# A change to a kernel

A Trainium2 kernel in raw Bass. Each change is traced through the code before it is run; then its result is given, and at the end why.

## The inputs

From the reference program:

~~~python
kernel_name = 'mk_perceiver_d1_seqx_r8_60ffd0'
~~~

The reference program's inputs, by name, type and shape:

~~~text
x: float32 [1, 128, 512]
ctx_4096: float32 [1, 2048, 512]
L0_xattn_Wq: float32 [1536, 512]
L0_xattn_Wk: float32 [384, 512]
L0_xattn_Wv: float32 [384, 512]
L0_xattn_Wo: float32 [512, 1536]
L0_attn_W_in: float32 [2048, 512]
L0_attn_conv_w: float32 [1024, 4]
L0_attn_conv_b: float32 [1024]
L0_attn_Wx: float32 [64, 1024]
L0_attn_dt_ln_w: float32 [32]
L0_attn_b_ln_w: float32 [16]
L0_attn_c_ln_w: float32 [16]
L0_attn_Wdt: float32 [1024, 32]
L0_attn_dt_bias: float32 [1024]
L0_attn_A: float32 [1024, 16]
L0_attn_D_param: float32 [1024]
L0_attn_W_out: float32 [512, 1024]
L0_ffn_gate_w: int32 [512, 1792]
L0_ffn_gate_z: int32 [4, 1792]
L0_ffn_gate_s: float32 [4, 1792]
L0_ffn_up_w: int32 [512, 1792]
L0_ffn_up_z: int32 [4, 1792]
L0_ffn_up_s: float32 [4, 1792]
L0_ffn_down_w: int32 [1792, 512]
L0_ffn_down_z: int32 [14, 512]
L0_ffn_down_s: float32 [14, 512]
~~~

## The kernel

This version passes the check below. Parts that the changes do not touch are left out, as marked.

~~~python
from contextlib import ExitStack
import concourse.bass as bass
from concourse import mybir
F32 = mybir.dt.float32
F32R = mybir.dt.float32r
I32 = mybir.dt.int32
ALU = mybir.AluOpType
ACT = mybir.ActivationFunctionType
AX_X = mybir.AxisListType.X
P = 128
T = 128
D = 512
KD = D // P
CTX = 2048
S = CTX + T
KV, G, HD = 4, 4, 96
HK = HD + 1
VW = HD + 2
CH = 256
NCH = 1 + CTX // CH
KT = S // P
NT = KV * KT
LAG = 3
DI = 1024
DT = DI // P
N = 16
R = 32
TAPS = 4
I = 1792
IT = I // P
GI = 4
ZC = 448
SCALE = float(HD) ** -0.5
LN_EPS = 1e-5
RMS_EPS = 1e-6
def chunk_cols(j):
    return (CTX, CTX + T) if j == 0 else ((j - 1) * CH, j * CH)
def build(nc, A, out):
    with ExitStack() as ctx:
        count = [0]
        def sem(name):
            return ctx.enter_context(nc.semaphore(name))
        def bank(name):
            return ctx.enter_context(nc.psum_tensor(name, [P, 512], F32))
        def at(offset, name, shape, dt=F32):
            with ExitStack() as hold:
                if offset:
                    count[0] += 1
                    hold.enter_context(nc.sbuf_tensor(f"skip{count[0]}", [P, offset // 4], F32))
                return hold.enter_context(nc.sbuf_tensor(name, shape, dt))
        class Row:
            def __init__(self, start):
                self.at = start
            def put(self, name, shape, dt=F32):
                n = 4
                for s in shape[1:]:
                    n *= s
                t = at(self.at, name, shape, dt)
                self.at += (n + 31) // 32 * 32
                return t
# ... lines 61 to 75 left out
        ident_r = fixed.put("ident_r", [P, P], F32R)
        zs = fixed.at
        x_nT = at(zs, "x_nT", [P, KD, T])
        s_b = [at(zs + 2048 * i, f"s_b{i}", [P, D]) for i in range(2)]
        k_at = zs + 4096
        keys = Row(k_at)
        KH = keys.put("KH", [HK, KV, S], F32R)
        kl_at = keys.at
        KL = keys.put("KL", [HK, KV, S], F32R)
        vh_at = keys.at
        VH = keys.put("VH", [P, KV, KT, VW], F32R)
        vl_at = keys.at
        VL = keys.put("VL", [P, KV, KT, VW], F32R)
        q_at = keys.at
        QH = keys.put("QH", [HK, KV, G * T], F32R)
        QL = keys.put("QL", [HK, KV, G * T], F32R)
        r_at = keys.at
        z_b = [at(q_at + 8192 * i, f"z_b{i}", [P, D], I32) for i in range(2)]
        proj = Row(r_at)
        WKH, WKL, WVH, WVL = [proj.put(n, [P, KD, KV * HD], F32R) for n in ("WKH", "WKL", "WVH", "WVL")]
        HH = [proj.put(f"HH{i}", [P, KD, CH], F32R) for i in range(2)]
        HL = [proj.put(f"HL{i}", [P, KD, CH], F32R) for i in range(2)]
# ... lines 98 to 100 left out
        PR = [att.put(f"PR{i}", [P, G * T]) for i in range(3)]
        PH = [att.put(f"PH{i}", [P, G * T], F32R) for i in range(4)]
        PL = [att.put(f"PL{i}", [P, G * T], F32R) for i in range(4)]
        WO = [att.put(f"WO{i}", [HD, G, D]) for i in range(2)]
# ... lines 105 to 112 left out
        w_dt = at(k_at + tail + 2048, "w_dt", [R + 1, DI])
        w_dn = at(vh_at, "w_dn", [P, IT - 1, D])
        w_dnx = at(kl_at + tail, "w_dnx", [P, 1, D])
        w_inu = at(vl_at, "w_inu", [P, KD, DI])
        w_ing = at(r_at, "w_ing", [P, KD, DI])
        mam = Row(r_at + 2048)
        B_b = mam.put("B_b", [P, N, T])
        C_b = mam.put("C_b", [P, N, T])
# ... lines 121 to 127 left out
        dBu = [at(o, f"dBu{i}", [P, N, T]) for i, o in enumerate((vl_at, vl_at + 8192, q_at + 10240))]
        du = at(vl_at + 16384, "du", [P, DT, T])
        g_s = at(vl_at + 20480, "g_s", [P, DT, T])
        g_raw = at(q_at + 4096, "g_raw", [P, DT, T])
        x_T = x_n[:, :].rearrange("p (k t) -> p k t", k=KD)
        small = Row(q_at + 2048)
        sp = small.put("sp", [P, R + 2 * N])
# ... lines 135 to 145 left out
        banks = [bank(f"bank{i}") for i in range(8)]
        aux = [[banks[4], banks[5]], [banks[6], banks[7]]]
        names = (
            "x_in wk_in wv_in wo_in0 wo_in1 wout_in winu_in wing_in wx_in par_in ctx_in0 ctx_in1 wq_in0 wq_in1 "
            "z_in0 z_in1 wgate_in wup_in wdn_in out_done "
            "consts pads stat_ok rstd_ok xn_ok wk_split wv_split ctx_split wraw_free wq_free raw_free "
            "kv_filled kv_high kv_free aux_filled0 aux_filled1 aux_free0 aux_free1 q_high xT_copy xT_high tail_low "
            "proj_done q_ok max_ok negmax_ok s_filled exp_ok ph_ok pl_pool pl_dve pv_ok head_done o_raw_ok recip_ok on_ok bc_last ident_ok "
            "o_proj x1_ok deq_sub deq_pool deq_dve x2T_tr x2T_ok u_filled g_filled uraw_ok conv_a conv_ok sil_a u_ok graw_ok gsil_a gs_ok "
            "ssm_filled sp_ok ss_ok rms_ok spn_ok tr_filled dtbc_ok bc_low delta_filled dl_a delta_ok du_ok "
            "bb_filled bb_ok zero_ok dA_ok dBu_ok scan_ok yc_ok y_filled y1_ok y2_ok y2_used mo_filled x2_ok x3T_tr x3T_ok "
            "gu_filled fs_a h_part h_ok gu_free down_filled fin_ok act_seq dve_seq"
        ).split()
        q = {n: sem(n) for n in names}
# ... lines 160 to 163 left out
        def add_aux(item):
            aux_items.append(item)
# ... lines 166 to 190 left out
        def aux_of(item):
            i = aux_index[item]
            return i % 2, i // 2
        def piece(kind, g, c):
            if kind == "down":
                return w_dn[:, g, :] if g < IT - 1 else w_dnx[:, 0, :]
            return (w_gate if kind == "gate" else w_up)[:, g, c * ZC:(c + 1) * ZC]
        units = [u for h in range(KV) for u in units_of(h)]
        owner = [h for h in range(KV) for _ in units_of(h)]
        def scaled(u):
            kinds = [units[i][0] == "down" for i in range(u + 1)]
            if kinds[-1]:
                return q["deq_dve"], sum(kinds)
            return q["deq_pool"], len(kinds) - sum(kinds)
        def deq_at(s):
            h, t = s // KT, s % KT
            return int(1 <= h < KV and 5 <= t < 5 + len(units_of(h - 1)))
        def low_part(s):
            if s % 6 == 2:
                return q["pl_dve"], s // 6 + 1
            return q["pl_pool"], s + 1 - (s + 3) // 6
        block = ctx.enter_context(nc.Block())
        @block.sync
        def _(sp_q):
            def load(dst, src, s):
                sp_q.dma_start(dst, src).then_inc(q[s], 16)
            load(x_res[:], A["x"], "x_in")
            load(w_raw[0][:], A["wk"], "wk_in")
# ... lines 219 to 222 left out
            for j in range(1, NCH):
                if nq < KV:
                    if nq < 2:
                        sp_q.wait_ge(q["wraw_free"], nq + 1)
                    else:
                        sp_q.wait_ge(q["wq_free"], nq - 1)
                    load(w_raw[nq % 2][:], A["wq"][:, :, nq * G * HD:(nq + 1) * G * HD], f"wq_in{nq % 2}")
                    nq += 1
                if j + 2 < NCH:
                    sp_q.wait_ge(q["raw_free"], j)
                    load(c_raw[(j + 1) % 2][:], A["ctx"][:, :, (j + 1) * CH:(j + 2) * CH], f"ctx_in{(j + 1) % 2}")
            load(conv_w[:], A["conv_w"], "par_in")
# ... lines 235 to 239 left out
            load(ln_w[R + N:R + 2 * N, :], A["ln_c"], "par_in")
            sp_q.wait_ge(q["proj_done"], 1)
            load(WO[0][:], A["wo"][:, 0:G, :], "wo_in0")
            load(WO[1][:], A["wo"][:, G:2 * G, :], "wo_in1")
            load(w_out[:], A["w_out"], "wout_in")
            unit = 0
            for h in range(KV):
                sp_q.wait_ge(q["head_done"], h + 1)
                if h == KV - 1:
                    load(w_ing[:], A["w_in"][:, :, DI:2 * DI], "wing_in")
                    load(w_x[:], A["w_x"], "wx_in")
                    load(w_dt[0:R, :], A["w_dt"], "wx_in")
                    load(w_dt[R:R + 1, :], A["dt_bias"], "wx_in")
                load(w_gate[:, h, :].bitcast(I32), A["gate_w"][:, h, :], "wgate_in")
                load(w_up[:, h, :].bitcast(I32), A["up_w"][:, h, :], "wup_in")
                lo, hi = down_tiles(h)
                load(w_dn[:, lo:min(hi, IT - 1), :].bitcast(I32), A["down_w"][:, lo:min(hi, IT - 1), :], "wdn_in")
                if hi == IT:
                    load(w_dnx[:].bitcast(I32), A["down_w"][:, IT - 1:IT, :], "wdn_in")
                if h == KV - 2:
                    load(w_inu[:], A["w_in"][:, :, 0:DI], "winu_in")
                for kind, g, c in units_of(h):
                    if unit >= 2:
                        sp_q.wait_ge(*scaled(unit - 2))
                    z, s = A[kind + "_z"], A[kind + "_s"]
                    n = D if kind == "down" else ZC
                    cols = slice(c * n, (c + 1) * n)
                    load(z_b[unit % 2][:, 0:n], z[g:g + 1, cols].to_broadcast([P, n]), f"z_in{unit % 2}")
                    load(s_b[unit % 2][:, 0:n], s[g:g + 1, cols].to_broadcast([P, n]), f"z_in{unit % 2}")
                    unit += 1
                if h + 2 < KV:
                    sp_q.wait_ge(q["o_proj"], h + 1)
                    load(WO[h % 2][:], A["wo"][:, (h + 2) * G:(h + 3) * G, :], f"wo_in{h % 2}")
            sp_q.wait_ge(q["fin_ok"], 1)
            sp_q.dma_start(out, y_out[:]).then_inc(q["out_done"], 16)
            sp_q.wait_ge(q["out_done"], 16)
        @block.gpsimd
        def _(pool):
            pool.memset(ident[:], 0.0).then_inc(q["zero_ok"], 1)
            pool.memset(eps[:, 0:1], LN_EPS)
            pool.memset(eps[:, 1:2], RMS_EPS)
            pool.memset(neg_max[:], 0.0)
            pool.memset(ones_row[:], 1.0)
            pool.wait_ge(q["zero_ok"], 1)
            pool.affine_select(out=ident[:], in_=ident[:], compare_op=ALU.not_equal, fill=1.0, base=0,
                               pattern=[[-1, P]], channel_multiplier=1).then_inc(q["consts"], 1)
            for j in range(1, NCH):
                b = (j - 1) % 2
                pool.wait_ge(q[f"ctx_in{b}"], 16 * ((j - 1) // 2 + 1))
                if j >= 2:
                    pool.wait_ge(q["kv_filled"], kv_items_upto(j - 2))
                pool.tensor_scalar(HH[j % 2][:], c_raw[b][:], 1.0, None, ALU.mult).then_inc(q["ctx_split"], 1)
                pool.wait_ge(q["ctx_split"], 2 * j - 1)
                pool.tensor_tensor(HL[j % 2][:], c_raw[b][:], HH[j % 2][:].bitcast(F32),
                                   ALU.subtract).then_inc(q["ctx_split"], 1)
                pool.wait_ge(q["ctx_split"], 2 * j)
                pool.sem_inc(q["raw_free"], 1)
                if j == 1:
                    for m, (cells, value) in enumerate(((KH[HD:HK, :, :], 1.0), (KL[HD:HK, :, :], 0.0),
                                                        (QL[HD:HK, :, :], 0.0), (VH[:, :, :, HD:VW], 1.0),
                                                        (VL[:, :, :, HD:VW], 0.0))):
                        pool.memset(cells.bitcast(F32), value).then_inc(q["pads"], 1)
                        pool.wait_ge(q["pads"], m + 1)
            unit = 0
            def scale_unit():
                nonlocal unit
                kind, g, c = units[unit]
                if kind != "down":
                    pool.wait_ge(q["deq_sub"], unit + 1)
                    w = piece(kind, g, c)
                    pool.tensor_tensor(w, w, s_b[unit % 2][:, 0:ZC], ALU.mult).then_inc(q["deq_pool"], 1)
                unit += 1
            for s in range(NT):
                if s % 6 != 2:
                    pool.wait_ge(q["ph_ok"], s + 1)
                    if s >= 4:
                        pool.wait_ge(q["pv_ok"], s - 3)
                    pool.tensor_tensor(PL[s % 4][:], PR[s % 3][:], PH[s % 4][:].bitcast(F32),
                                       ALU.subtract).then_inc(q["pl_pool"], 1)
                for _ in range(deq_at(s)):
                    scale_unit()
            while unit < len(units):
                scale_unit()
            pool.wait_ge(q["delta_ok"], 2)
            for b in range(2):
                last = pool.memset(dA[b][:, :, 0:1], 0.0)
            last.then_inc(q["zero_ok"], 1)
            pool.wait_ge(q["bb_ok"], 4)
            pool.wait_ge(q["du_ok"], 1)
            for i in range(DT):
                if i >= 3:
                    pool.wait_ge(q["y_filled"], i - 2)
                pool.tensor_tensor(dBu[i % 3][:], B_b[:], du[:, i:i + 1, :].to_broadcast([P, N, T]),
                                   ALU.mult).then_inc(q["dBu_ok"], 1)
        @block.scalar
        def _(act):
            def rstd(src, dst, e, scale=1.0):
                act.activation(dst, src, ACT.Ln, bias=e, scale=scale).then_inc(q["act_seq"], 1)
                seq[0] += 1
                act.wait_ge(q["act_seq"], seq[0])
                return act.activation(dst, dst, ACT.Exp, scale=-0.5)
            seq = [0]
            def chain(ins):
                ins.then_inc(q["act_seq"], 1)
                seq[0] += 1
                act.wait_ge(q["act_seq"], seq[0])
# ... lines 346 to 349 left out
            def evac_aux(item):
                pair, k = aux_of(item)
                act.wait_ge(aux_filled[pair], k + 1)
                src = aux[pair][0]
                if item[0] == "xT":
                    v = src[:, :].rearrange("p (k t) -> p k t", k=KD)
                    act.activation(x_nT[:], v, ACT.Copy).then_inc(q["xT_copy"], 1)
                    act.activation(HH[0][:, :, 0:T], v, ACT.Copy).then_inc(q["xT_high"], 1)
                elif item[0] == "q":
                    act.activation(QH[0:HD, item[1], :], src[0:HD, :], ACT.Copy).then_inc(q["q_high"], 1)
                elif item[0] == "nm":
                    act.activation(QH[HD:HK, item[1], :], src[HD:HK, :], ACT.Copy).then_inc(aux_free[pair], 1)
# ... lines 362 to 402 left out
            rstd(stats[:, 7:8], norm[:, 0:1], eps[:, 0:1]).then_inc(q["rstd_ok"], 1)
            act.wait_ge(q["x2T_tr"], 1)
            act.activation(x_T, banks[4][:, :].rearrange("p (k t) -> p k t", k=KD), ACT.Copy).then_inc(q["x2T_ok"], 1)
            def sigmoid(dst, src):
                chain(act.activation(dst, src, ACT.Exp, scale=-1.0))
                chain(act.activation(dst, dst, ACT.Ln, bias=1.0))
                return act.activation(dst, dst, ACT.Exp, scale=-1.0)
            act.wait_ge(q["par_in"], 16 * 7)
            for half in range(2):
                tiles = range(4 * half, 4 * half + 4)
                act.wait_ge(q["u_filled"], half + 1)
                chain(act.activation(u_raw[:, 4 * half:4 * half + 4, :],
                                     banks[half][:, :].rearrange("p (i t) -> p i t", i=4), ACT.Copy))
                for i in tiles:
                    last = act.activation(u_c[:, i, :], u_raw[:, i, :], ACT.Identity,
                                          bias=conv_b[:, i:i + 1], scale=conv_w[:, i, TAPS - 1:TAPS])
                last.then_inc(q["conv_a"], 1)
            for half in range(2):
                sl = slice(4 * half, 4 * half + 4)
                act.wait_ge(q["conv_ok"], 4 * (half + 1))
                sigmoid(sig[:, sl, :], u_c[:, sl, :]).then_inc(q["sil_a"], 1)
            act.wait_ge(q["ssm_filled"], 1)
            act.activation(sp[:], banks[4][:, 0:R + 2 * N], ACT.Copy).then_inc(q["sp_ok"], 1)
            act.wait_ge(q["ss_ok"], 1)
            chain(act.activation(norm[:, 2:3], norm[:, 2:3], ACT.Ln, bias=eps[:, 1:2], scale=1.0 / R))
            chain(act.activation(norm[:, 3:5], norm[:, 3:5], ACT.Ln, bias=eps[:, 1:2], scale=1.0 / N))
            act.activation(norm[:, 2:5], norm[:, 2:5], ACT.Exp, scale=-0.5).then_inc(q["rms_ok"], 1)
            act.wait_ge(q["tr_filled"], 1)
            act.activation(dt_t[0:R, :], banks[5][0:R, 0:T], ACT.Copy, scale=ln_w[0:R, :]).then_inc(q["dtbc_ok"], 1)
            for dst in (bc_t, bc_h):
                act.activation(dst[R:R + 2 * N, :], banks[5][R:R + 2 * N, 0:T], ACT.Copy,
                               scale=ln_w[R:R + 2 * N, :]).then_inc(q["dtbc_ok"], 1)
            for half in range(2):
                sl = slice(4 * half, 4 * half + 4)
                act.wait_ge(q["delta_filled"], half + 1)
                z = banks[6 + half][:, :].rearrange("p (i t) -> p i t", i=4)
                chain(act.activation(sig[:, sl, :], z, ACT.Abs))
                chain(act.activation(sig[:, sl, :], sig[:, sl, :], ACT.Exp, scale=-1.0))
                act.activation(sig[:, sl, :], sig[:, sl, :], ACT.Ln, bias=1.0).then_inc(q["dl_a"], 1)
            for k in range(8):
                act.wait_ge(q["bb_filled"], k + 1)
                dst = (B_b if k < 4 else C_b)[:, 4 * (k % 4):4 * (k % 4) + 4, :]
                src = banks[(0, 1, 4, 5)[k % 4]][:, :].rearrange("p (i t) -> p i t", i=4)
                act.activation(dst, src, ACT.Copy).then_inc(q["bb_ok"], 1)
            act.wait_ge(q["delta_ok"], 2)
            act.wait_ge(q["zero_ok"], 2)
            for i in range(DT):
                if i >= 2:
                    act.wait_ge(q["scan_ok"], i - 1)
                for m in range(N):
                    last = act.activation(dA[i % 2][:, m, 1:T], delta[:, i, 1:T], ACT.Exp, scale=a_par[:, i, m:m + 1])
                last.then_inc(q["dA_ok"], 1)
                if i == 0:
                    act.wait_ge(q["g_filled"], 2)
                    for half in range(2):
                        act.activation(g_raw[:, 4 * half:4 * half + 4, :],
                                       banks[2 + half][:, :].rearrange("p (i t) -> p i t", i=4),
                                       ACT.Copy).then_inc(q["graw_ok"], 1)
                    act.wait_ge(q["graw_ok"], 2)
                    sigmoid(g_s[:], g_raw[:]).then_inc(q["gsil_a"], 1)
            act.wait_ge(q["stat_ok"], 3)
            rstd(stats[:, 7:8], norm[:, 0:1], eps[:, 0:1]).then_inc(q["rstd_ok"], 1)
            act.wait_ge(q["x3T_tr"], 1)
            act.activation(x_T, banks[4][:, :].rearrange("p (k t) -> p k t", k=KD), ACT.Copy).then_inc(q["x3T_ok"], 1)
            for m in range(ffn_groups()):
                n = min(GI, IT - GI * m) * T
                act.wait_ge(q["gu_filled"], m + 1)
                if m >= 2:
                    act.wait_ge(q["h_part"], m - 1)
                sigmoid(f_sig[m % 2][:, 0:n], banks[2 * (m % 2)][:, 0:n]).then_inc(q["fs_a"], 1)
        @block.vector
        def _(dve):
            seq = [0]
            def chain(ins):
                ins.then_inc(q["dve_seq"], 1)
                seq[0] += 1
                dve.wait_ge(q["dve_seq"], seq[0])
            def norm_rows(k):
                chain(dve.bn_stats(stats[:, 0:6], x_res[:]))
                dve.bn_aggr(stats[:, 6:8], stats[:, 0:6]).then_inc(q["stat_ok"], 1)
                dve.wait_ge(q["stat_ok"], k + 1)
                dve.wait_ge(q["rstd_ok"], k + 1)
                dve.tensor_scalar(x_n[:], x_res[:], stats[:, 6:7], norm[:, 0:1],
                                  ALU.subtract, ALU.mult).then_inc(q["xn_ok"], 1)
# ... lines 487 to 506 left out
            def take_aux(item):
                pair, k = aux_of(item)
                a, b = aux[pair]
                dve.wait_ge(aux_filled[pair], k + 1)
                if item[0] == "q":
                    h = item[1]
                    dve.wait_ge(q["q_high"], h + 1)
                    dve.tensor_tensor(QL[0:HD, h, :], a[0:HD, :], QH[0:HD, h, :].bitcast(F32),
                                      ALU.subtract).then_inc(aux_free[pair], 1)
                elif item[0] == "mx":
                    _, h, j = item
                    lo, hi = chunk_cols(j)
                    w = hi - lo
                    for m, bk in enumerate((a, b)):
                        last = dve.tensor_reduce(part_max[:, 2 * m:2 * m + 2, j],
                                                 bk[:, 0:2 * w].rearrange("p (g t) -> p g t", g=2), AX_X, ALU.max)
                    last.then_inc(aux_free[pair], 1)
                    if j == NCH - 1:
                        dve.wait_ge(aux_free[pair], k + 1)
                        dve.tensor_reduce(neg_max[:, HD + G * h:HD + G * (h + 1)], part_max[:], AX_X, ALU.max,
                                          negate=True).then_inc(q["max_ok"], 1)
                        dve.wait_ge(q["max_ok"], h + 1)
            def bc_take(hd):
                pair, k = aux_of(("bc", hd))
                dve.wait_ge(aux_filled[pair], k + 1)
                if hd >= 1:
                    dve.wait_ge(q["o_proj"], hd)
                dve.tensor_tensor(o_n[:], o_raw[0:HD, :], aux[pair][0][0:HD, :], ALU.mult).then_inc(q["on_ok"], 1)
                dve.wait_ge(q["on_ok"], hd + 1)
                dve.sem_inc(aux_free[pair], 1)
            def recip(g):
                cols = slice(g * T, (g + 1) * T)
                dve.reciprocal(o_raw[HD:HK, cols], o_raw[HD:HK, cols]).then_inc(q["recip_ok"], 1)
            unit = 0
            def zero_unit():
                nonlocal unit
                kind, g, c = units[unit]
                h = owner[unit]
                loads = h + 1 if (kind, g) != ("down", IT - 1) else KV + 1
                dve.wait_ge(q[{"gate": "wgate_in", "up": "wup_in", "down": "wdn_in"}[kind]], 16 * loads)
                dve.wait_ge(q[f"z_in{unit % 2}"], 32 * (unit // 2 + 1))
                w = piece(kind, g, c)
                n = D if kind == "down" else ZC
                dve.tensor_tensor(w, w.bitcast(I32), z_b[unit % 2][:, 0:n], ALU.subtract).then_inc(q["deq_sub"], 1)
                if kind == "down":
                    dve.wait_ge(q["deq_sub"], unit + 1)
                    dve.tensor_tensor(w, w, s_b[unit % 2][:], ALU.mult).then_inc(q["deq_dve"], 1)
                unit += 1
            n = 0
            for j in range(NCH):
                lo, hi = chunk_cols(j)
                for part in range(kv_parts(j)):
# ... lines 559 to 564 left out
                    else:
                        v = src[:, 0:KV * HD].rearrange("p (h d) -> p h d", h=KV)
                        kt = lo // P + part - 2
                        dve.tensor_tensor(VL[:, :, kt, 0:HD], v, VH[:, :, kt, 0:HD].bitcast(F32),
                                          ALU.subtract).then_inc(q["kv_free"], 1)
                    n += 1
                for item in pre[j]:
                    take_aux(item)
            dve.wait_ge(q["proj_done"], 1)
            for s in range(NT + LAG):
                h, t = s // KT, s % KT
                if s < NT and s % 6 == 2:
                    dve.wait_ge(q["ph_ok"], s + 1)
                    if s >= 4:
                        dve.wait_ge(q["pv_ok"], s - 3)
                    dve.tensor_tensor(PL[s % 4][:], PR[s % 3][:], PH[s % 4][:].bitcast(F32),
                                      ALU.subtract).then_inc(q["pl_dve"], 1)
                for _ in range(deq_at(s)):
                    zero_unit()
                for item in step_extra[s]:
                    if item[0] == "mx":
                        take_aux(item)
# ... lines 587 to 590 left out
                    recip(fin % KT)
                if fin >= 0 and fin % KT == G + 1:
                    bc_take(fin // KT)
            dve.wait_ge(q["o_raw_ok"], KV)
            recip(0)
            for g in range(G):
                if g + 1 < G:
                    recip(g + 1)
                dve.wait_ge(q["bc_last"], g + 1)
                if g == 0:
                    dve.wait_ge(q["o_proj"], KV - 1)
                cols = slice(g * T, (g + 1) * T)
                dve.tensor_tensor(o_n[:, cols], o_raw[0:HD, cols], banks[4 + g][0:HD, 0:T], ALU.mult).then_inc(q["on_ok"], 1)
            dve.wait_ge(q["o_proj"], KV)
            chain(dve.tensor_tensor(x_res[:], banks[3][:, :], x_res[:], ALU.add))
            norm_rows(1)
            while units[unit][0] != "down":
                zero_unit()
            for half in range(2):
                dve.wait_ge(q["conv_a"], half + 1)
                for shift in range(1, TAPS):
                    for i in range(4 * half, 4 * half + 4):
                        dve.scalar_tensor_tensor(u_c[:, i, shift:T], u_raw[:, i, 0:T - shift],
                                                 conv_w[:, i, TAPS - 1 - shift:TAPS - shift], u_c[:, i, shift:T],
                                                 ALU.mult, ALU.add).then_inc(q["conv_ok" if shift == TAPS - 1 else "dve_seq"], 1)
                        if shift < TAPS - 1:
                            seq[0] += 1
                    if shift < TAPS - 1:
                        dve.wait_ge(q["dve_seq"], seq[0])
            for half in range(2):
                sl = slice(4 * half, 4 * half + 4)
                dve.wait_ge(q["sil_a"], half + 1)
                dve.tensor_tensor(u_c[:, sl, :], u_c[:, sl, :], sig[:, sl, :], ALU.mult).then_inc(q["u_ok"], 1)
            zero_unit()
            dve.memset(dt_t[R:R + 1, :], 1.0).then_inc(q["dtbc_ok"], 1)
            dve.wait_ge(q["sp_ok"], 1)
            chain(dve.tensor_tensor(sq[:], sp[:], sp[:], ALU.mult))
# ... lines 628 to 631 left out
            for a, (lo, hi) in enumerate(((0, R), (R, R + N), (R + N, R + 2 * N))):
                dve.tensor_scalar(sp[:, lo:hi], sp[:, lo:hi], norm[:, 2 + a:3 + a], None,
                                  ALU.mult).then_inc(q["spn_ok"], 1)
            dve.wait_ge(q["dtbc_ok"], 4)
            dve.tensor_tensor(bc_l[R:, :], bc_t[R:, :], bc_h[R:, :].bitcast(F32), ALU.subtract).then_inc(q["bc_low"], 1)
            zero_unit()
            zero_unit()
            zero_unit()
            for half in range(2):
                sl = slice(4 * half, 4 * half + 4)
                dve.wait_ge(q["dl_a"], half + 1)
                z = banks[6 + half][:, :].rearrange("p (i t) -> p i t", i=4)
                dve.scalar_tensor_tensor(delta[:, sl, :], z, 0.0, sig[:, sl, :], ALU.max, ALU.add).then_inc(q["delta_ok"], 1)
            dve.wait_ge(q["delta_ok"], 2)
            dve.tensor_tensor(du[:], delta[:], u_c[:], ALU.mult).then_inc(q["du_ok"], 1)
            def gate_out(i):
                dve.wait_ge(q["y_filled"], i + 1)
                if i >= 2:
                    dve.wait_ge(q["y2_used"], i - 1)
                dve.scalar_tensor_tensor(y1[i % 2][:], u_c[:, i, :], d_par[:, i:i + 1], banks[6 + i % 2][:, 0:T],
                                         ALU.mult, ALU.add).then_inc(q["y1_ok"], 1)
                dve.wait_ge(q["y1_ok"], i + 1)
                dve.tensor_tensor(y2[i % 2][:], y1[i % 2][:], g_s[:, i, :], ALU.mult).then_inc(q["y2_ok"], 1)
            for i in range(DT):
                b = i % 2
                dve.wait_ge(q["dA_ok"], i + 1)
                dve.wait_ge(q["dBu_ok"], i + 1)
                flat = dBu[i % 3][:].rearrange("p n t -> p (n t)")
                dve.tensor_tensor_scan(flat, dA[b][:].rearrange("p n t -> p (n t)"), flat, 0.0,
                                       ALU.mult, ALU.add).then_inc(q["scan_ok"], 1)
                dve.wait_ge(q["scan_ok"], i + 1)
                if i == 0:
                    dve.wait_ge(q["bb_ok"], 8)
                dve.tensor_tensor(dBu[i % 3][:], dBu[i % 3][:], C_b[:], ALU.mult).then_inc(q["yc_ok"], 1)
                if i == 0:
                    zero_unit()
                    dve.wait_ge(q["gsil_a"], 1)
                    dve.tensor_tensor(g_s[:], g_s[:], g_raw[:], ALU.mult).then_inc(q["gs_ok"], 1)
                    dve.wait_ge(q["gs_ok"], 1)
                else:
                    gate_out(i - 1)
            gate_out(DT - 1)
            assert unit == len(units)
            dve.wait_ge(q["mo_filled"], 1)
            chain(dve.tensor_tensor(x_res[:], banks[2][:, :], x_res[:], ALU.add))
            norm_rows(2)
            for m in range(ffn_groups()):
# ... lines 679 to 682 left out
                dve.tensor_tensor(hs, banks[2 * (m % 2) + 1][:, 0:n], f_sig[m % 2][:, 0:n],
                                  ALU.mult).then_inc(q["h_part"], 1)
            dve.wait_ge(q["down_filled"], 1)
            dve.tensor_tensor(y_out[:], banks[5][:, :], x_res[:], ALU.add).then_inc(q["fin_ok"], 1)
        @block.tensor
        def _(pe):
            def mm3(dst, wh, wl, xh, xl, start, stop):
                pe.matmul(dst, wh, xh, start=start, stop=False)
                pe.matmul(dst, wh, xl, start=False, stop=False)
                return pe.matmul(dst, wl, xh, start=False, stop=stop)
# ... lines 693 to 773 left out
            def project_head(hd, g):
                pe.wait_ge(q["on_ok"], hd + g + 1)
                if g == 0:
                    pe.wait_ge(q[f"wo_in{hd % 2}"], 16 * (hd // 2 + 1))
                last = pe.matmul(banks[3][:, :], o_n[:, g * T:(g + 1) * T], WO[hd % 2][:, g, :],
                                 start=False, stop=(g == G - 1))
                if g == G - 1:
                    last.then_inc(q["o_proj"], 1)
            def project_out(hd):
                pe.wait_ge(q["on_ok"], hd + 1)
                pe.wait_ge(q[f"wo_in{hd % 2}"], 16 * (hd // 2 + 1))
                for g in range(G):
                    last = pe.matmul(banks[3][:, :], o_n[:, g * T:(g + 1) * T], WO[hd % 2][:, g, :],
                                     start=(hd == 0 and g == 0), stop=False)
                last.then_inc(q["o_proj"], 1)
# ... lines 789 to 826 left out
            def transposes(k, done):
                pe.wait_ge(q["xn_ok"], k + 1)
                for k4 in range(KD):
                    last = pe.transpose(banks[4][:, k4 * T:(k4 + 1) * T], x_n[:, k4 * P:(k4 + 1) * P], ident[:])
                last.then_inc(q[done], 1)
# ... lines 832 to 843 left out
            for i in range(DT):
                pe.wait_ge(q["u_ok"], i // 4 + 1)
                last = pe.matmul(banks[4][:, 0:R + 2 * N], u_c[:, i, :], w_x[:, i, :], start=(i == 0), stop=(i == DT - 1))
            last.then_inc(q["ssm_filled"], 1)
# ... lines 848 to 854 left out
                    last.then_inc(q["delta_filled"], 1)
            for k in range(8):
                if k >= 4:
                    pe.wait_ge(q["bb_ok"], k - 3)
                if k == 0:
                    pe.wait_ge(q["bc_low"], 1)
                    pe.wait_ge(q["ident_ok"], 1)
                for m in range(4):
# ... lines 863 to 866 left out
                    last = pe.matmul(dst, pick, bc_l[R:R + 2 * N, :], start=False, stop=True)
                last.then_inc(q["bb_filled"], 1)
            def mamba_out(i):
                pe.wait_ge(q["y2_ok"], i + 1)
                if i == 0:
                    pe.wait_ge(q["graw_ok"], 2)
                    pe.wait_ge(q["wout_in"], 16)
                last = pe.matmul(banks[2][:, :], y2[i % 2][:], w_out[:, i, :], start=(i == 0), stop=(i == DT - 1))
                last.then_inc(q["y2_used"], 1)
            pe.wait_ge(q["delta_ok"], 2)
            for i in range(DT):
                pe.wait_ge(q["yc_ok"], i + 1)
                if i >= 2:
                    pe.wait_ge(q["y1_ok"], i - 1)
                for m in range(N):
                    last = pe.matmul(banks[6 + i % 2][:, 0:T], ident[:], dBu[i % 3][:, m, :],
                                     start=(m == 0), stop=(m == N - 1))
                last.then_inc(q["y_filled"], 1)
                if i >= 1:
                    mamba_out(i - 1)
            mamba_out(DT - 1)
            pe.wait_ge(q["y2_used"], DT)
            pe.sem_inc(q["mo_filled"], 1)
            def down(m):
                pe.wait_ge(q["h_part"], m + 1)
                for i in range(GI * m, min(GI * m + GI, IT)):
                    w = w_dn[:, i, :] if i < IT - 1 else w_dnx[:, 0, :]
                    last = pe.matmul(banks[5][:, :], h_T[:, i, :], w, start=(i == 0), stop=(i == IT - 1))
                if m == ffn_groups() - 1:
                    last.then_inc(q["down_filled"], 1)
# ... lines 897 to 914 left out
def ffn_groups():
    return (IT + GI - 1) // GI
def kv_parts(j):
    return 3 if j == 0 else 2 + CH // P
def key_moves(dst, src, part, lo, hi):
    w = hi - lo
    if part == 0:
        moves = [(dst[0:HD, 0:2, lo:hi], src[0:HD, 0:2 * w].rearrange("p (h t) -> p h t", h=2))]
    else:
        moves = [(dst[0:HD, 2, lo:hi], src[0:HD, 0:w])]
    third = HD // (KV - 1)
    for m in range(2 - part):
        tile = 2 * part + m
        moves.append((dst[tile * third:(tile + 1) * third, KV - 1, lo:hi], src[HD:P, m * w:(m + 1) * w]))
    return moves
def kv_items_upto(j):
    return sum(kv_parts(i) for i in range(j + 1))
def down_tiles(h):
    lo = (h * KT * VW) // D
    hi = ((h + 1) * KT * VW) // D
    return lo, (IT if h == KV - 1 else hi)
def units_of(h):
    u = [(k, h, c) for k in ("gate", "up") for c in range(I // ZC)]
    lo, hi = down_tiles(h)
    return u + [("down", i, 0) for i in range(lo, hi)]
def kernel(**inputs):
# ... lines 941 to 943 left out
    def rows(a, parts=P):
        return np.ascontiguousarray(a.reshape(-1, parts, a.shape[-1]).transpose(1, 0, 2))
# ... lines 946 to 978 left out
    for name, a in data.items():
        a = np.ascontiguousarray(a)
        arrays["in_" + name] = a
        aps[name] = nc.dram_tensor("in_" + name, a.shape, mybir.dt.from_np(a.dtype), kind="ExternalInput").ap()
    out = nc.dram_tensor("y", (T, D), F32, kind="ExternalOutput").ap()
# ... lines 984 to 987 left out
~~~

## The check

Each version is built for the chip and then run in the instruction-level simulator with its race detector on. The run must end, and the outputs must be finite and agree with the reference within bounds. A version can fail by a data race, a semaphore race, a deadlock, NaN or inf, wrong values, a read of memory that it has not written, or a refusal by the build. The simulator fills memory that was never written with NaN and refuses most reads of bytes that still belong to an earlier tile. The race detector takes semaphore waits and drains, with what follows from them, as order. Queue order serves between TensorE's matmuls and transposes, except in the row-tile case below; on another engine it does not order a compute instruction's write after an earlier compute instruction's read, whatever the distance. It also counts as data races, when nothing orders them, two engines on one PSUM bank and 32-partition quadrant, reads included; two matmuls from different row tiles of one tiling mode into one bank and quadrant; and two Pool instructions in which different Q7 cores both read or both write the same 16 partitions, the cores being counted from each operand's start partition. A wait on an engine's compute instruction covers its earlier compute instructions. Most reads of SBUF or PSUM bytes last written under another tensor's name are refused, padding included.

## Change 1, to the kernel above

~~~diff
--- before.py
+++ after.py
@@ -76,7 +76,6 @@
         ident_r = fixed.put("ident_r", [P, P], F32R)
         zs = fixed.at
         x_nT = at(zs, "x_nT", [P, KD, T])
-        s_b = [at(zs + 2048 * i, f"s_b{i}", [P, D]) for i in range(2)]
         k_at = zs + 4096
         keys = Row(k_at)
         KH = keys.put("KH", [HK, KV, S], F32R)
@@ -90,7 +89,9 @@
         QH = keys.put("QH", [HK, KV, G * T], F32R)
         QL = keys.put("QL", [HK, KV, G * T], F32R)
         r_at = keys.at
-        z_b = [at(q_at + 8192 * i, f"z_b{i}", [P, D], I32) for i in range(2)]
+        ZB = D * 4
+        z_b = [at(o, f"z_b{i}", [P, D], I32) for i, o in enumerate((q_at, q_at + 4 * ZB, vl_at, q_at + 5 * ZB, q_at + 3 * ZB))]
+        s_b = [at(o, f"s_b{i}", [P, D]) for i, o in enumerate((zs, zs + ZB, vl_at + ZB, vl_at, vl_at + 12 * ZB))]
         proj = Row(r_at)
         WKH, WKL, WVH, WVL = [proj.put(n, [P, KD, KV * HD], F32R) for n in ("WKH", "WKL", "WVH", "WVL")]
         HH = [proj.put(f"HH{i}", [P, KD, CH], F32R) for i in range(2)]
@@ -113,7 +114,7 @@
         w_dt = at(k_at + tail + 2048, "w_dt", [R + 1, DI])
         w_dn = at(vh_at, "w_dn", [P, IT - 1, D])
         w_dnx = at(kl_at + tail, "w_dnx", [P, 1, D])
-        w_inu = at(vl_at, "w_inu", [P, KD, DI])
+        w_inu = at(vl_at + ZB, "w_inu", [P, KD, DI])
         w_ing = at(r_at, "w_ing", [P, KD, DI])
         mam = Row(r_at + 2048)
         B_b = mam.put("B_b", [P, N, T])
@@ -128,7 +129,6 @@
         dBu = [at(o, f"dBu{i}", [P, N, T]) for i, o in enumerate((vl_at, vl_at + 8192, q_at + 10240))]
         du = at(vl_at + 16384, "du", [P, DT, T])
         g_s = at(vl_at + 20480, "g_s", [P, DT, T])
-        g_raw = at(q_at + 4096, "g_raw", [P, DT, T])
         x_T = x_n[:, :].rearrange("p (k t) -> p k t", k=KD)
         small = Row(q_at + 2048)
         sp = small.put("sp", [P, R + 2 * N])
@@ -147,13 +147,13 @@
         aux = [[banks[4], banks[5]], [banks[6], banks[7]]]
         names = (
             "x_in wk_in wv_in wo_in0 wo_in1 wout_in winu_in wing_in wx_in par_in ctx_in0 ctx_in1 wq_in0 wq_in1 "
-            "z_in0 z_in1 wgate_in wup_in wdn_in out_done "
+            "z_in0 z_in1 z_in2 wgate_in wup_in wdn_in out_done "
             "consts pads stat_ok rstd_ok xn_ok wk_split wv_split ctx_split wraw_free wq_free raw_free "
             "kv_filled kv_high kv_free aux_filled0 aux_filled1 aux_free0 aux_free1 q_high xT_copy xT_high tail_low "
             "proj_done q_ok max_ok negmax_ok s_filled exp_ok ph_ok pl_pool pl_dve pv_ok head_done o_raw_ok recip_ok on_ok bc_last ident_ok "
-            "o_proj x1_ok deq_sub deq_pool deq_dve x2T_tr x2T_ok u_filled g_filled uraw_ok conv_a conv_ok sil_a u_ok graw_ok gsil_a gs_ok "
+            "o_proj x1_ok deq_sub deq_pool deq_dve x2T_tr x2T_ok u_filled g_filled uraw_ok conv_a conv_ok sil_a u_ok gsil_a gs_ok "
             "ssm_filled sp_ok ss_ok rms_ok spn_ok tr_filled dtbc_ok bc_low delta_filled dl_a delta_ok du_ok "
-            "bb_filled bb_ok zero_ok dA_ok dBu_ok scan_ok yc_ok y_filled y1_ok y2_ok y2_used mo_filled x2_ok x3T_tr x3T_ok "
+            "bb_filled bb_act bb_dve zero_ok dA_ok dBu_dve dBu_pool scan_ok yc_ok y_filled y1_ok y2_ok y2_used mo_filled x2_ok x3T_tr x3T_ok "
             "gu_filled fs_a h_part h_ok gu_free down_filled fin_ok act_seq dve_seq"
         ).split()
         q = {n: sem(n) for n in names}
@@ -197,6 +197,10 @@
             return (w_gate if kind == "gate" else w_up)[:, g, c * ZC:(c + 1) * ZC]
         units = [u for h in range(KV) for u in units_of(h)]
         owner = [h for h in range(KV) for _ in units_of(h)]
+        def zeros_at(u):
+            return z_b[u % 3 if u % 3 < 2 else (2, 3, 3, 4)[owner[u]]]
+        def scales_at(u):
+            return s_b[u % 3 if u % 3 < 2 else (2, 3, 3, 4)[owner[u]]]
         def scaled(u):
             kinds = [units[i][0] == "down" for i in range(u + 1)]
             if kinds[-1]:
@@ -204,11 +208,14 @@
             return q["deq_pool"], len(kinds) - sum(kinds)
         def deq_at(s):
             h, t = s // KT, s % KT
-            return int(1 <= h < KV and 5 <= t < 5 + len(units_of(h - 1)))
+            return (1 + (t in (12, 14))) * int(h >= 1 and t >= 8) if h < KV else 0
         def low_part(s):
             if s % 6 == 2:
                 return q["pl_dve"], s // 6 + 1
             return q["pl_pool"], s + 1 - (s + 3) // 6
+        def bcast(k):
+            return ((B_b if k < 4 else C_b)[:, 4 * (k % 4):4 * (k % 4) + 4, :],
+                    banks[(0, 1, 4, 5)[k % 4]][:, :].rearrange("p (i t) -> p i t", i=4))
         block = ctx.enter_context(nc.Block())
         @block.sync
         def _(sp_q):
@@ -243,6 +250,15 @@
             load(WO[1][:], A["wo"][:, G:2 * G, :], "wo_in1")
             load(w_out[:], A["w_out"], "wout_in")
             unit = 0
+            def load_unit():
+                nonlocal unit
+                if unit >= 3:
+                    sp_q.wait_ge(*scaled(unit - 3))
+                kind, g, c = units[unit]
+                n = D if kind == "down" else ZC
+                for dst, src in ((zeros_at(unit), A[kind + "_z"]), (scales_at(unit), A[kind + "_s"])):
+                    load(dst[:, 0:n], src[g:g + 1, c * n:(c + 1) * n].to_broadcast([P, n]), f"z_in{unit % 3}")
+                unit += 1
             for h in range(KV):
                 sp_q.wait_ge(q["head_done"], h + 1)
                 if h == KV - 1:
@@ -251,6 +267,8 @@
                     load(w_dt[0:R, :], A["w_dt"], "wx_in")
                     load(w_dt[R:R + 1, :], A["dt_bias"], "wx_in")
                 load(w_gate[:, h, :].bitcast(I32), A["gate_w"][:, h, :], "wgate_in")
+                for _ in range(3):
+                    load_unit()
                 load(w_up[:, h, :].bitcast(I32), A["up_w"][:, h, :], "wup_in")
                 lo, hi = down_tiles(h)
                 load(w_dn[:, lo:min(hi, IT - 1), :].bitcast(I32), A["down_w"][:, lo:min(hi, IT - 1), :], "wdn_in")
@@ -258,15 +276,8 @@
                     load(w_dnx[:].bitcast(I32), A["down_w"][:, IT - 1:IT, :], "wdn_in")
                 if h == KV - 2:
                     load(w_inu[:], A["w_in"][:, :, 0:DI], "winu_in")
-                for kind, g, c in units_of(h):
-                    if unit >= 2:
-                        sp_q.wait_ge(*scaled(unit - 2))
-                    z, s = A[kind + "_z"], A[kind + "_s"]
-                    n = D if kind == "down" else ZC
-                    cols = slice(c * n, (c + 1) * n)
-                    load(z_b[unit % 2][:, 0:n], z[g:g + 1, cols].to_broadcast([P, n]), f"z_in{unit % 2}")
-                    load(s_b[unit % 2][:, 0:n], s[g:g + 1, cols].to_broadcast([P, n]), f"z_in{unit % 2}")
-                    unit += 1
+                while unit < len(units) and owner[unit] == h:
+                    load_unit()
                 if h + 2 < KV:
                     sp_q.wait_ge(q["o_proj"], h + 1)
                     load(WO[h % 2][:], A["wo"][:, (h + 2) * G:(h + 3) * G, :], f"wo_in{h % 2}")
@@ -307,7 +318,7 @@
                 if kind != "down":
                     pool.wait_ge(q["deq_sub"], unit + 1)
                     w = piece(kind, g, c)
-                    pool.tensor_tensor(w, w, s_b[unit % 2][:, 0:ZC], ALU.mult).then_inc(q["deq_pool"], 1)
+                    pool.tensor_tensor(w, w, scales_at(unit)[:, 0:ZC], ALU.mult).then_inc(q["deq_pool"], 1)
                 unit += 1
             for s in range(NT):
                 if s % 6 != 2:
@@ -324,13 +335,14 @@
             for b in range(2):
                 last = pool.memset(dA[b][:, :, 0:1], 0.0)
             last.then_inc(q["zero_ok"], 1)
-            pool.wait_ge(q["bb_ok"], 4)
+            pool.wait_ge(q["bb_act"], 2)
+            pool.wait_ge(q["bb_dve"], 2)
             pool.wait_ge(q["du_ok"], 1)
-            for i in range(DT):
+            for i in range(1, DT):
                 if i >= 3:
                     pool.wait_ge(q["y_filled"], i - 2)
                 pool.tensor_tensor(dBu[i % 3][:], B_b[:], du[:, i:i + 1, :].to_broadcast([P, N, T]),
-                                   ALU.mult).then_inc(q["dBu_ok"], 1)
+                                   ALU.mult).then_inc(q["dBu_pool"], 1)
         @block.scalar
         def _(act):
             def rstd(src, dst, e, scale=1.0):
@@ -417,10 +429,16 @@
                     last = act.activation(u_c[:, i, :], u_raw[:, i, :], ACT.Identity,
                                           bias=conv_b[:, i:i + 1], scale=conv_w[:, i, TAPS - 1:TAPS])
                 last.then_inc(q["conv_a"], 1)
+            def gate_sigmoid(half):
+                act.wait_ge(q["g_filled"], half + 1)
+                sigmoid(g_s[:, 4 * half:4 * half + 4, :],
+                        banks[2 + half][:, :].rearrange("p (i t) -> p i t", i=4)).then_inc(q["gsil_a"], 1)
             for half in range(2):
                 sl = slice(4 * half, 4 * half + 4)
                 act.wait_ge(q["conv_ok"], 4 * (half + 1))
                 sigmoid(sig[:, sl, :], u_c[:, sl, :]).then_inc(q["sil_a"], 1)
+                if half == 0:
+                    gate_sigmoid(0)
             act.wait_ge(q["ssm_filled"], 1)
             act.activation(sp[:], banks[4][:, 0:R + 2 * N], ACT.Copy).then_inc(q["sp_ok"], 1)
             act.wait_ge(q["ss_ok"], 1)
@@ -432,6 +450,7 @@
             for dst in (bc_t, bc_h):
                 act.activation(dst[R:R + 2 * N, :], banks[5][R:R + 2 * N, 0:T], ACT.Copy,
                                scale=ln_w[R:R + 2 * N, :]).then_inc(q["dtbc_ok"], 1)
+            gate_sigmoid(1)
             for half in range(2):
                 sl = slice(4 * half, 4 * half + 4)
                 act.wait_ge(q["delta_filled"], half + 1)
@@ -439,11 +458,10 @@
                 chain(act.activation(sig[:, sl, :], z, ACT.Abs))
                 chain(act.activation(sig[:, sl, :], sig[:, sl, :], ACT.Exp, scale=-1.0))
                 act.activation(sig[:, sl, :], sig[:, sl, :], ACT.Ln, bias=1.0).then_inc(q["dl_a"], 1)
-            for k in range(8):
+            for k in range(2):
                 act.wait_ge(q["bb_filled"], k + 1)
-                dst = (B_b if k < 4 else C_b)[:, 4 * (k % 4):4 * (k % 4) + 4, :]
-                src = banks[(0, 1, 4, 5)[k % 4]][:, :].rearrange("p (i t) -> p i t", i=4)
-                act.activation(dst, src, ACT.Copy).then_inc(q["bb_ok"], 1)
+                dst, src = bcast(k)
+                act.activation(dst, src, ACT.Copy).then_inc(q["bb_act"], 1)
             act.wait_ge(q["delta_ok"], 2)
             act.wait_ge(q["zero_ok"], 2)
             for i in range(DT):
@@ -452,14 +470,6 @@
                 for m in range(N):
                     last = act.activation(dA[i % 2][:, m, 1:T], delta[:, i, 1:T], ACT.Exp, scale=a_par[:, i, m:m + 1])
                 last.then_inc(q["dA_ok"], 1)
-                if i == 0:
-                    act.wait_ge(q["g_filled"], 2)
-                    for half in range(2):
-                        act.activation(g_raw[:, 4 * half:4 * half + 4, :],
-                                       banks[2 + half][:, :].rearrange("p (i t) -> p i t", i=4),
-                                       ACT.Copy).then_inc(q["graw_ok"], 1)
-                    act.wait_ge(q["graw_ok"], 2)
-                    sigmoid(g_s[:], g_raw[:]).then_inc(q["gsil_a"], 1)
             act.wait_ge(q["stat_ok"], 3)
             rstd(stats[:, 7:8], norm[:, 0:1], eps[:, 0:1]).then_inc(q["rstd_ok"], 1)
             act.wait_ge(q["x3T_tr"], 1)
@@ -544,13 +554,13 @@
                 h = owner[unit]
                 loads = h + 1 if (kind, g) != ("down", IT - 1) else KV + 1
                 dve.wait_ge(q[{"gate": "wgate_in", "up": "wup_in", "down": "wdn_in"}[kind]], 16 * loads)
-                dve.wait_ge(q[f"z_in{unit % 2}"], 32 * (unit // 2 + 1))
+                dve.wait_ge(q[f"z_in{unit % 3}"], 32 * (unit // 3 + 1))
                 w = piece(kind, g, c)
                 n = D if kind == "down" else ZC
-                dve.tensor_tensor(w, w.bitcast(I32), z_b[unit % 2][:, 0:n], ALU.subtract).then_inc(q["deq_sub"], 1)
+                dve.tensor_tensor(w, w.bitcast(I32), zeros_at(unit)[:, 0:n], ALU.subtract).then_inc(q["deq_sub"], 1)
                 if kind == "down":
                     dve.wait_ge(q["deq_sub"], unit + 1)
-                    dve.tensor_tensor(w, w, s_b[unit % 2][:], ALU.mult).then_inc(q["deq_dve"], 1)
+                    dve.tensor_tensor(w, w, scales_at(unit)[:], ALU.mult).then_inc(q["deq_dve"], 1)
                 unit += 1
             n = 0
             for j in range(NCH):
@@ -579,8 +589,6 @@
                         dve.wait_ge(q["pv_ok"], s - 3)
                     dve.tensor_tensor(PL[s % 4][:], PR[s % 3][:], PH[s % 4][:].bitcast(F32),
                                       ALU.subtract).then_inc(q["pl_dve"], 1)
-                for _ in range(deq_at(s)):
-                    zero_unit()
                 for item in step_extra[s]:
                     if item[0] == "mx":
                         take_aux(item)
@@ -591,6 +599,8 @@
                     recip(fin % KT)
                 if fin >= 0 and fin % KT == G + 1:
                     bc_take(fin // KT)
+                for _ in range(deq_at(s)):
+                    zero_unit()
             dve.wait_ge(q["o_raw_ok"], KV)
             recip(0)
             for g in range(G):
@@ -604,7 +614,7 @@
             dve.wait_ge(q["o_proj"], KV)
             chain(dve.tensor_tensor(x_res[:], banks[3][:, :], x_res[:], ALU.add))
             norm_rows(1)
-            while units[unit][0] != "down":
+            for _ in range(3):
                 zero_unit()
             for half in range(2):
                 dve.wait_ge(q["conv_a"], half + 1)
@@ -621,7 +631,7 @@
                 sl = slice(4 * half, 4 * half + 4)
                 dve.wait_ge(q["sil_a"], half + 1)
                 dve.tensor_tensor(u_c[:, sl, :], u_c[:, sl, :], sig[:, sl, :], ALU.mult).then_inc(q["u_ok"], 1)
-            zero_unit()
+                zero_unit()
             dve.memset(dt_t[R:R + 1, :], 1.0).then_inc(q["dtbc_ok"], 1)
             dve.wait_ge(q["sp_ok"], 1)
             chain(dve.tensor_tensor(sq[:], sp[:], sp[:], ALU.mult))
@@ -634,9 +644,8 @@
                                   ALU.mult).then_inc(q["spn_ok"], 1)
             dve.wait_ge(q["dtbc_ok"], 4)
             dve.tensor_tensor(bc_l[R:, :], bc_t[R:, :], bc_h[R:, :].bitcast(F32), ALU.subtract).then_inc(q["bc_low"], 1)
-            zero_unit()
-            zero_unit()
-            zero_unit()
+            for _ in range(3):
+                zero_unit()
             for half in range(2):
                 sl = slice(4 * half, 4 * half + 4)
                 dve.wait_ge(q["dl_a"], half + 1)
@@ -644,6 +653,21 @@
                 dve.scalar_tensor_tensor(delta[:, sl, :], z, 0.0, sig[:, sl, :], ALU.max, ALU.add).then_inc(q["delta_ok"], 1)
             dve.wait_ge(q["delta_ok"], 2)
             dve.tensor_tensor(du[:], delta[:], u_c[:], ALU.mult).then_inc(q["du_ok"], 1)
+            for k in range(2, 8):
+                dve.wait_ge(q["bb_filled"], k + 1)
+                dst, src = bcast(k)
+                dve.tensor_copy(dst, src).then_inc(q["bb_dve"], 1)
+                if k == 3:
+                    dve.wait_ge(q["du_ok"], 1)
+                    dve.wait_ge(q["bb_act"], 2)
+                    dve.wait_ge(q["bb_dve"], 2)
+                    dve.tensor_tensor(dBu[0][:], B_b[:], du[:, 0:1, :].to_broadcast([P, N, T]),
+                                      ALU.mult).then_inc(q["dBu_dve"], 1)
+            dve.wait_ge(q["gsil_a"], 2)
+            for half in range(2):
+                sl = slice(4 * half, 4 * half + 4)
+                dve.tensor_tensor(g_s[:, sl, :], g_s[:, sl, :], banks[2 + half][:, :].rearrange("p (i t) -> p i t", i=4),
+                                  ALU.mult).then_inc(q["gs_ok"], 1)
             def gate_out(i):
                 dve.wait_ge(q["y_filled"], i + 1)
                 if i >= 2:
@@ -655,21 +679,20 @@
             for i in range(DT):
                 b = i % 2
                 dve.wait_ge(q["dA_ok"], i + 1)
-                dve.wait_ge(q["dBu_ok"], i + 1)
+                dve.wait_ge(*((q["dBu_dve"], 1) if i == 0 else (q["dBu_pool"], i)))
                 flat = dBu[i % 3][:].rearrange("p n t -> p (n t)")
                 dve.tensor_tensor_scan(flat, dA[b][:].rearrange("p n t -> p (n t)"), flat, 0.0,
                                        ALU.mult, ALU.add).then_inc(q["scan_ok"], 1)
                 dve.wait_ge(q["scan_ok"], i + 1)
                 if i == 0:
-                    dve.wait_ge(q["bb_ok"], 8)
+                    dve.wait_ge(q["bb_dve"], 6)
                 dve.tensor_tensor(dBu[i % 3][:], dBu[i % 3][:], C_b[:], ALU.mult).then_inc(q["yc_ok"], 1)
                 if i == 0:
-                    zero_unit()
-                    dve.wait_ge(q["gsil_a"], 1)
-                    dve.tensor_tensor(g_s[:], g_s[:], g_raw[:], ALU.mult).then_inc(q["gs_ok"], 1)
-                    dve.wait_ge(q["gs_ok"], 1)
+                    dve.wait_ge(q["gs_ok"], 2)
                 else:
                     gate_out(i - 1)
+                if 1 <= i < 6:
+                    zero_unit()
             gate_out(DT - 1)
             assert unit == len(units)
             dve.wait_ge(q["mo_filled"], 1)
@@ -855,7 +878,7 @@
                     last.then_inc(q["delta_filled"], 1)
             for k in range(8):
                 if k >= 4:
-                    pe.wait_ge(q["bb_ok"], k - 3)
+                    pe.wait_ge(*((q["bb_act"], k - 3) if k < 6 else (q["bb_dve"], k - 5)))
                 if k == 0:
                     pe.wait_ge(q["bc_low"], 1)
                     pe.wait_ge(q["ident_ok"], 1)
@@ -869,7 +892,7 @@
             def mamba_out(i):
                 pe.wait_ge(q["y2_ok"], i + 1)
                 if i == 0:
-                    pe.wait_ge(q["graw_ok"], 2)
+                    pe.wait_ge(q["gs_ok"], 2)
                     pe.wait_ge(q["wout_in"], 16)
                 last = pe.matmul(banks[2][:, :], y2[i % 2][:], w_out[:, i, :], start=(i == 0), stop=(i == DT - 1))
                 last.then_inc(q["y2_used"], 1)
~~~

### Trace

**Step 1. The hunks in order.**
- Layout: `s_b` becomes five tiles at `zs, zs+ZB, vl_at+ZB, vl_at, vl_at+12*ZB`. `z_b` becomes five at `q_at, q_at+4ZB, vl_at, q_at+5ZB, q_at+3ZB`. ZB is 2048.
- `w_inu` moves up by 2048 bytes. `g_raw` goes.
- Names: `z_in2`, `bb_act`, `bb_dve`, `dBu_dve`, `dBu_pool` arrive; `graw_ok`, `bb_ok`, `dBu_ok` go.
- `zeros_at`, `scales_at`, a new `deq_at`, and `bcast`.
- SP: `load_unit`, three slots, three units before `w_up`.
- Pool: `scales_at`; waits `bb_act`/`bb_dve` 2; `dBu` from i=1.
- ACT: `gate_sigmoid` from banks 2, 3 into `g_s`, earlier; broadcasts only k=0, 1.
- DVE: `zero_unit` later in each step; tail calls 3, 1+1, 3, then five in the scan; copies k=2..7; `dBu[0]`; the gate product from PSUM.
- PE: waits on `bb_act`/`bb_dve` and `gs_ok`.

**Step 2. Byte map.** VL is 4·17·98·4 = 26656 bytes, 6664 per head. QH and QL are 8192 each, 2048 per head.
- Owner 0, slot 2: `z_b[2]` and `s_b[2]` cover vl_at 0..4096, inside VL head 0.
- Owners 1 and 2: `z_b[3]` is q_at+10240, QL head 1; `s_b[3]` is vl_at.
- Owner 3: `z_b[4]` is q_at+6144, QH head 3; `s_b[4]` is vl_at 24576..26624, VL head 3.
- `z_b[0]` is QH head 0 and `z_b[1]` is QL head 0.

Each first load follows `sp_q.wait_ge(q["head_done"], h + 1)`: 1, 2 and 4 for owners 0, 1 and 3. The prefetch of three takes only units of owner h, since the earlier `while` stopped at that owner. No live head is overwritten.

**Step 3. Unit counts.** `down_tiles` gives 0..3, 3..6, 6..9, 9..14, so owners have 11, 11, 11, 13 units, 46 in all. `deq_at` gives t=8..16, nine steps, plus one each at 12 and 14: 11 per head for heads 1..3, 33 in all. DVE steps with h=4 give 0. The tail adds 3+2+3 (33..40) and i=1..5 (41..45). This makes 46, so the assert holds. Units 41..45 are the downs, and Pool's last waited value is `deq_sub` 41 for unit 40, raised before `delta_ok`.

**Step 4. Can slot 2 clobber itself when its address changes?** Unit 8 uses `z_b[2]` at vl_at; unit 11 loads `s_b[3]` at the same vl_at. Its load waits `scaled(8)`, `deq_dve` 1, after both DVE reads. Unit 35 waits `scaled(32)`. In mid run, unit 29 waits `scaled(26)`, a Pool count; Pool's multiply itself waited `deq_sub`, so the zero read is covered too. Each `z_in` semaphore gets 32 per use, and the next use starts only after DVE passed the previous wait. Neither a stale fill nor an ambiguous count arises.

**Step 5. `w_inu` at vl_at 2048..18432.** It loads at h=2, after `head_done` 3; VL heads 0..2 end at 19992. Its overlap with `s_b[2]` (units 2, 5, 8) is ordered by `scaled(8)` before unit 11. `s_b[3]` ends at 2048, where it starts. It now overlaps `du` (16384..20480), but DVE writes `du` long after `conv_a` 2, which follows ACT's `u_filled` 2 and so PE's reads of `w_inu`. Closed by `dve.wait_ge(q["conv_a"], half + 1)`.

**Step 6. Does any wait circle?** DVE at t=14 of head 1 needs a load that waits for the unit three earlier, handled by Pool at t=12. Pool at that step needs earlier `ph_ok` and `pv_ok`. At t=8 DVE runs `bc_take` (fin%17=5) before its unit, while Pool may sit in `scale_unit` after having issued PL for s. PE needs only PL of s-3 for its lagged PV at step s. The body of kernel and start_aux is partly left out, so the exact step of "bc" is not visible; the printed lag leaves room. In the tail, unit 36 needs `scaled(33)`, and Pool is then in its `while`. Units 44 and 45 need 41 and 42, scaled on DVE at i=1 and 2. SP issues `w_up` after waiting only on old units. No cycle appears.

**Step 7. Broadcast.** Banks go 0,1,4,5,0,1,4,5. PE k=4, 5 wait `bb_act` 1, 2; k=6, 7 wait `bb_dve` 1, 2, the copies of k=2 and 3, in banks 4 and 5. DVE copies k=4, 5 from banks 0, 1 after `bb_filled` 5, 6, which follow ACT's reads. DVE passes `bb_filled` 3 while ACT may be on bank 1, a different bank. B_b is whole at `bb_act` 2 plus `bb_dve` 2; both readers wait for both. C_b is whole at `bb_dve` 6. The copies are fp32 PSUM reads, legal for VectorE.

**Step 8. `dBu`.** DVE writes `dBu[0]` at vl_at 0..8192. The last reader of `s_b[3]` is unit 32, covered by `scaled(32)` and then the `z_in2` wait for unit 35. The scan waits `dBu_dve` 1, then `dBu_pool` i. Pool's i=3 reuse of `dBu[0]` waits `y_filled` 1. `dBu[2]` starts at q_at+10240, where `z_b[1]` ends; `z_b[3]` is dead by then. The late unit 45 uses q_at and zs, unit 44 uses q_at+6144 and vl_at+24576; `g_s` ends at 24576. Printed tensors do not meet.

**Step 9. Gate path.** ACT writes `g_s` at 20480..24576 after `g_filled`; VL head 3 is dead, `w_inu` ends lower. DVE waits `gsil_a` 2, so ACT's reads of banks 2 and 3 and PE's fills are over. PE's `mamba_out` waits `gs_ok` 2 before `start` in bank 2. `gate_out` first runs after `gs_ok` 2. A VectorE product takes one PSUM input here, within what the Trainium skill's page on PSUM allows. ACT asks for `g_filled` 1 before `ssm_filled`; PE's gate fill lies in omitted lines. If it stands before the ssm loop, as the semaphore list suggests, nothing blocks.

**Step 10. Same-engine hazards on DVE.** The new copies write B_b and C_b bytes, most of them held earlier by `w_ing`, whose PE reads precede `bb_filled`. `dBu[0]` reads DVE's own copies and `du` behind waits on `bb_dve` 2 and `du_ok` 1. The product of scan 0 follows `scan_ok` 1. These are true waits, as the Trainium skill's VectorE page requires, rather than reliance on its DRAIN.

**Step 11. Weighing.** No printed line gives a race, a stuck wait or a stale name. Riskiest is the shared vl_at between `z_b[2]`, `s_b[3]`, and `dBu[0]`, closed by `sp_q.wait_ge(*scaled(unit - 3))`. What remains open is the unseen placement of small tensors around q_at+4096..8192 and the early life of `g_s`. The forecast is a pass.

Verdict before the run: it passes the check (chance of passing: 77 in 100).

### Result

The version passed the check.

## Why change 1 passed

A near version failed with a data race:

~~~text
RaceCondition: Single-core race (core 0)
WRITE(dBu2) without proper synchronization with prior op WRITE(z_b3) that updates z_in2 to 432, but this WRITE only waited on z_in2 >= 416. The prior op is SDMA packets on HWDGE queue of SP (qSPDynamicHW) engines 0,1,2,3,4,5,6,7,8,9,10,11,12,13,14,15 (#127 on engine 0).
Prior Instruction I-235 :  SP DMACopy wait:S[deq_pool]>=30 out=[dt.int32@z_b3_set:[[512, 128], [1, 512]]] in=[dt.int32@in_down_z_set+4608:[[0, 128], [1, 512]]] queue=qSPDynamicHW mode=Copy oob_is_err=True cce_op=AluOpType.bypass single_packet=False ant_dge_precooked=True  update:S[z_in2]+=16
[cut]
~~~

From that version to this one:

~~~diff
--- before.py
+++ after.py
@@ -91,5 +91,5 @@
         r_at = keys.at
         ZB = D * 4
-        z_b = [at(o, f"z_b{i}", [P, D], I32) for i, o in enumerate((q_at, q_at + 4 * ZB, vl_at, q_at + 5 * ZB))]
+        z_b = [at(o, f"z_b{i}", [P, D], I32) for i, o in enumerate((q_at, q_at + 4 * ZB, vl_at, q_at + 5 * ZB, q_at + 3 * ZB))]
         s_b = [at(o, f"s_b{i}", [P, D]) for i, o in enumerate((zs, zs + ZB, vl_at + ZB, vl_at, vl_at + 12 * ZB))]
         proj = Row(r_at)
@@ -199,5 +199,5 @@
         owner = [h for h in range(KV) for _ in units_of(h)]
         def zeros_at(u):
-            return z_b[u % 3 if u % 3 < 2 or owner[u] == 0 else 3]
+            return z_b[u % 3 if u % 3 < 2 else (2, 3, 3, 4)[owner[u]]]
         def scales_at(u):
             return s_b[u % 3 if u % 3 < 2 else (2, 3, 3, 4)[owner[u]]]
~~~

The easiest place to break is owner 3's third slot. `units_of` gives 46 units, and 41 to 45 are owner 3's down pieces. DVE takes them at scan trips i=1 to 5. Pool writes `dBu[2]` (q_at+10240 to q_at+18432) at i=2, where `if i >= 3` asks for no `y_filled`. So no byte of that range may still be a load target.

The near version returned slot 3 for owner 3 too, so `z_b[3]` at q_at+10240 took units 41 and 44. Its message fits unit 41. The source `in_down_z_set+4608` is row 9 of 512. `deq_pool` 30 is `scaled(38)`. `z_in2` 432 is the 27th increment of 16, the zeros of slot 2's 14th unit. The writer of `dBu2` was ordered only after 416, unit 38. The message does not print that writer; likely it is Pool's i=2 product.

Here `(2, 3, 3, 4)[owner[u]]` sends owner 3 to `z_b[4]`, q_at+6144 to q_at+8192, away from `dBu[2]`, wholly inside the bytes that the dropped `g_raw` held (q_at+4096 to q_at+8192). The last user of `z_b[3]` is unit 32, read before DVE reaches the tail.

The deciding rule is the message's: a write by a DMA of SP's queue and a later write by another engine to the same bytes need a semaphore path between them. The kernel before the change kept both zero buffers clear of `dBu[2]`.

On a chip. No chip run of this version is shown, and a pass in the simulator leaves that open.

The trace in hindsight. The forecast was right. Step 8 decided it: `z_b[3] is dead by then`, with unit 44 moved to q_at+6144 and vl_at+24576. It did not mention unit 41, which uses the same slot and is the one in the near version's message. Step 11 instead ranked the sharing at vl_at as riskiest, and the near run points to owner 3's third slot against `dBu[2]`. Steps 6 and 9 rested on left-out lines: where "bc" falls, and where PE fills the gate banks, the latter guessed from the semaphore list. Step 5 also leans on unprinted PE reads of `w_inu`, and step 10 on those of `w_ing`. The pass settles in the simulator those doubts and step 11's over small tensors near q_at+4096 and the early life of `g_s`.

To carry over. When dequantisation is moved later into a phase that reuses its buffers, list for each late unit the slot address it loads and compare it with every scratch tile written from then on, including first-trip writes that carry no reuse wait.
